# Reordered tail of the block loop (second-to-last block runs its SSM residual before its second feed-forward group), plus retimed start-up loads, idle matmuls and weight folding

A Trainium2 kernel in Tile, reviewed for correctness before it was run.

## The reference

~~~python
import numpy as np
import jax
import jax.numpy as jnp
def _softmax(x, axis=-1):
    return jax.nn.softmax(x, axis=axis)
def _gelu(x):
    return jax.nn.gelu(x, approximate=True)
def _silu(x):
    return jax.nn.silu(x)
def _sigmoid(x):
    return jax.nn.sigmoid(x)
def _layernorm(x, axis=-1, eps=1e-05):
    m = jnp.mean(x, axis=axis, keepdims=True)
    v = jnp.var(x, axis=axis, keepdims=True)
    return (x - m) / jnp.sqrt(v + eps)
def _scatter_add(tgt, idx, src, axis=0):
    return tgt.at[idx].add(src)
def _segment_sum(src, seg, n):
    return jax.ops.segment_sum(src, seg, n)
kernel_name = 'mk_cond_seq_d1_seqx_r2_a9e13e'
def setup_inputs(seed: int=0):
    np.random.seed(seed)
    _w = jnp.asarray
    def _rec_inputs():
        import jax
        import jax.numpy as jnp
        _rk = jax.random.key(seed)
        x = 7.22e-05 + 1 * jax.random.normal(jax.random.fold_in(_rk, 1), (2, 2048, 512), jnp.float32)
        _lenS = 2048 - jax.random.randint(jax.random.fold_in(_rk, 7), (2,), 0, max(1, 2048 // 4) + 1, jnp.int32)
        _lenS2 = 2048 - jax.random.randint(jax.random.fold_in(_rk, 8), (2,), 0, max(1, 2048 // 4) + 1, jnp.int32)
        cond_1024 = 0.0061147 + 1.02565 * jax.random.normal(jax.random.fold_in(_rk, 11), (2, 512), jnp.float32)
        return (x, cond_1024)
    x, cond_1024 = _rec_inputs()
    def _L0_cond_setup():
        import jax, jax.numpy as jnp
        import numpy as np
        DIM = 512
        FF_MULT = 2
        EPS = 1e-06
        def _ln(x):
            mu = jnp.mean(x, axis=-1, keepdims=True)
            var = jnp.mean(jnp.square(x - mu), axis=-1, keepdims=True)
            return (x - mu) * jax.lax.rsqrt(var + EPS)
        key = jax.random.key(seed)
        ks = jax.random.split(key, 12)
        b, n, d = (4, 1024, DIM)
        h = FF_MULT * d
        s = lambda fan_in: 1.0 / np.sqrt(fan_in)
        return {'x': jax.random.normal(ks[0], (b, n, d), jnp.float32), 't': jax.random.normal(ks[1], (b, d), jnp.float32), 'ada_w': jax.random.normal(ks[2], (d, 6 * d), jnp.float32) * s(d), 'ada_b': jnp.zeros((6 * d,), jnp.float32), 'ssm_w1': jax.random.normal(ks[3], (d, d), jnp.float32) * s(d), 'ssm_b1': jnp.zeros((d,), jnp.float32), 'ssm_w2': jax.random.normal(ks[4], (d, d), jnp.float32) * s(d), 'ssm_b2': jnp.zeros((d,), jnp.float32), 'ff_w1': jax.random.normal(ks[5], (d, h), jnp.float32) * s(d), 'ff_b1': jnp.zeros((h,), jnp.float32), 'ff_w2': jax.random.normal(ks[6], (h, d), jnp.float32) * s(h), 'ff_b2': jnp.zeros((d,), jnp.float32)}
    _L0_cond_all = _L0_cond_setup()
    _L0_cond_in = {k: v for k, v in _L0_cond_all.items() if k in ('ada_w', 'ada_b', 'ssm_w1', 'ssm_b1', 'ssm_w2', 'ssm_b2', 'ff_w1', 'ff_b1', 'ff_w2', 'ff_b2')}
    del _L0_cond_all
    return {'x': x, 'cond_1024': cond_1024, 'L0_cond_ada_w': _L0_cond_in['ada_w'], 'L0_cond_ada_b': _L0_cond_in['ada_b'], 'L0_cond_ssm_w1': _L0_cond_in['ssm_w1'], 'L0_cond_ssm_b1': _L0_cond_in['ssm_b1'], 'L0_cond_ssm_w2': _L0_cond_in['ssm_w2'], 'L0_cond_ssm_b2': _L0_cond_in['ssm_b2'], 'L0_cond_ff_w1': _L0_cond_in['ff_w1'], 'L0_cond_ff_b1': _L0_cond_in['ff_b1'], 'L0_cond_ff_w2': _L0_cond_in['ff_w2'], 'L0_cond_ff_b2': _L0_cond_in['ff_b2']}
def reference(x, cond_1024, L0_cond_ada_w, L0_cond_ada_b, L0_cond_ssm_w1, L0_cond_ssm_b1, L0_cond_ssm_w2, L0_cond_ssm_b2, L0_cond_ff_w1, L0_cond_ff_b1, L0_cond_ff_w2, L0_cond_ff_b2):
    import jax
    import jax.numpy as jnp
    def _L0_cond_ref(x, t, ada_w, ada_b, ssm_w1, ssm_b1, ssm_w2, ssm_b2, ff_w1, ff_b1, ff_w2, ff_b2):
        import jax, jax.numpy as jnp
        import numpy as np
        DIM = 512
        FF_MULT = 2
        EPS = 1e-06
        def _ln(x):
            mu = jnp.mean(x, axis=-1, keepdims=True)
            var = jnp.mean(jnp.square(x - mu), axis=-1, keepdims=True)
            return (x - mu) * jax.lax.rsqrt(var + EPS)
        emb = jnp.dot(jax.nn.silu(t), ada_w) + ada_b
        shift_msa, scale_msa, gate_msa, shift_mlp, scale_mlp, gate_mlp = jnp.split(emb, 6, axis=-1)
        norm = _ln(x) * (1.0 + scale_msa[:, None]) + shift_msa[:, None]
        h = jax.nn.gelu(jnp.dot(norm, ssm_w1) + ssm_b1, approximate=False)
        ssm_out = jnp.dot(h, ssm_w2) + ssm_b2
        x = x + gate_msa[:, None] * ssm_out
        norm2 = _ln(x) * (1.0 + scale_mlp[:, None]) + shift_mlp[:, None]
        hf = jax.nn.gelu(jnp.dot(norm2, ff_w1) + ff_b1, approximate=True)
        ff_out = jnp.dot(hf, ff_w2) + ff_b2
        x = x + gate_mlp[:, None] * ff_out
        return x
    x = _L0_cond_ref(x, cond_1024, L0_cond_ada_w, L0_cond_ada_b, L0_cond_ssm_w1, L0_cond_ssm_b1, L0_cond_ssm_w2, L0_cond_ssm_b2, L0_cond_ff_w1, L0_cond_ff_b1, L0_cond_ff_w2, L0_cond_ff_b2)
    return x
_drawn_inputs = setup_inputs
def setup_inputs(seed=0):
    import zlib
    import numpy as np
    out = dict(_drawn_inputs(seed))
    spreads = {'L0_cond_ada_b': (0.0, 0.1),
     'L0_cond_ssm_b1': (0.0, 0.1),
     'L0_cond_ssm_b2': (0.0, 0.1),
     'L0_cond_ff_b1': (0.0, 0.1),
     'L0_cond_ff_b2': (0.0, 0.1)}
    factors = {}
    for name, (base, spread) in spreads.items():
        noise = np.random.default_rng([zlib.crc32(name.encode()), seed]).standard_normal(out[name].shape)
        drawn = base * np.exp(spread * noise) if base else spread * noise
        out[name] = jnp.asarray(drawn.astype(out[name].dtype))
    for name, factor in factors.items():
        out[name] = (out[name] * factor).astype(out[name].dtype)
    return out
~~~

## The kernel before

This version passed the check below.

~~~python
from contextlib import ExitStack
import concourse.bass as bass
import concourse.tile as tile
from concourse import mybir
from concourse._compat import with_exitstack
from concourse.masks import make_identity
F32 = mybir.dt.float32
AF = mybir.ActivationFunctionType
ALU = mybir.AluOpType
EPS = 1e-06
@with_exitstack
def kernel_body(
    ctx: ExitStack,
    tc: tile.TileContext,
    x: bass.AP,
    cond: bass.AP,
    ada_w: bass.AP,
    ada_b: bass.AP,
    w1: bass.AP,
    b1: bass.AP,
    w2: bass.AP,
    b2: bass.AP,
    fw1: bass.AP,
    fb1: bass.AP,
    fw2: bass.AP,
    fb2: bass.AP,
    out: bass.AP,
):
    nc = tc.nc
    P = 128
    B, N, D = x.shape
    H = fw1.shape[1]
    KD = D // P
    KH = H // P
    C = 4
    TB = C * P
    HT = TB // 2
    NBLK = B * N // TB
    PER_B = N // TB
    NADA = ada_w.shape[1] // D
    const = ctx.enter_context(tc.tile_pool(name="const", bufs=1))
    big = ctx.enter_context(tc.tile_pool(name="big", bufs=8))
    sums = ctx.enter_context(tc.tile_pool(name="sums", bufs=5))
    work = ctx.enter_context(tc.tile_pool(name="work", bufs=1))
    small = ctx.enter_context(tc.tile_pool(name="small", bufs=3))
    ps_t = ctx.enter_context(tc.tile_pool(name="ps_t", bufs=2, space=bass.MemoryType.PSUM))
    ps_g = ctx.enter_context(tc.tile_pool(name="ps_g", bufs=2, space=bass.MemoryType.PSUM))
    ctx.enter_context(tc.manual_schedule())
    x_blk = x.flatten_outer_dims().rearrange("(i p c) d -> i p c d", p=P, c=C)
    out_blk = out.flatten_outer_dims().rearrange("(i p c) d -> i p c d", p=P, c=C)
    G = 32
    IDLE = 6
    R_COND, R_ADA = 0, B * KD
    R_B1 = R_ADA + NADA * KD
    R_FB1 = R_B1 + KD
    ROWS = R_FB1 + KH
    def big_tile(name):
        return big.tile([P, KD, D], F32, tag="big", name=name)
    xs = {}
    def load_x(i, pieces=1):
        xs[i] = big_tile(f"x_{i}")
        for s in range(pieces):
            c = slice(s * C // pieces, (s + 1) * C // pieces)
            nc.sync.dma_start(out=xs[i][:, c, :], in_=x_blk[i][:, c, :])
    ada = {}
    def load_ada(g):
        ada[g] = big_tile(f"ada_{g}")
        nc.sync.dma_start(
            out=ada[g], in_=ada_w[:, g * D : (g + 1) * D].rearrange("(k p) n -> p k n", p=P)
        )
    def load_w(name, w, t=None):
        if t is None:
            t = const.tile([P, w.shape[0] // P, w.shape[1]], F32, tag=name, name=name)
        nc.sync.dma_start(out=t, in_=w.rearrange("(k p) n -> p k n", p=P))
        return t
    def load_row(t, row):
        nc.sync.dma_start(out=t, in_=row.unsqueeze(0).to_broadcast([P, D]))
        return t
    rows = const.tile([ROWS, P], F32, tag="rows", name="rows")
    nc.scalar.dma_start(out=rows[R_COND:R_ADA, :], in_=cond.rearrange("b (k p) -> (b k) p", p=P))
    nc.scalar.dma_start(out=rows[R_ADA:R_B1, :], in_=ada_b.rearrange("(k p) -> k p", p=P))
    nc.scalar.dma_start(out=rows[R_B1:R_FB1, :], in_=b1.rearrange("(k p) -> k p", p=P))
    nc.scalar.dma_start(out=rows[R_FB1:ROWS, :], in_=fb1.rearrange("(k p) -> k p", p=P))
    ident = const.tile([P, P], F32, tag="ident", name="ident")
    make_identity(nc, ident)
    load_x(0, 2)
    load_ada(0)
    load_ada(1)
    w1_sb = load_w("w1", w1)
    load_ada(2)
    brows = big_tile("brows")
    nc.gpsimd.memset(brows[:, :2, :], 0.0)
    for n, g in enumerate((2, 5)):
        nc.scalar.dma_start(
            out=brows[:B, n, :], in_=ada_b[g * D : (g + 1) * D].unsqueeze(0).to_broadcast([B, D])
        )
    w2_sb = load_w("w2", w2)
    load_x(1)
    load_ada(3)
    load_ada(4)
    b2_bc = work.tile([P, D], F32, tag="gb", name="gb2_0", bufs=2)
    load_row(b2_bc, b2)
    fw1_sb = load_w("fw1", fw1)
    def ada_rows(g, bias=None, pa=None):
        if pa is None:
            pa = ps_g.tile([P, D], F32, tag="x", name=f"pada_{g}")
        for k in range(KD):
            nc.tensor.matmul(
                pa[k * G : (k + 1) * G, :],
                silu[:, k, :],
                ada[g][:, k, :],
                start=True,
                stop=True,
                tile_position=(0, k * G),
            )
        t = work.tile([P, D], F32, tag="tmp", name=f"adarows_{g}", bufs=4)
        if bias is None:
            nc.scalar.activation(t, pa, AF.Identity)
        else:
            nc.vector.tensor_tensor(t, pa, bias, ALU.add)
        return t
    mods = {}
    def modulation(g0, part, sums_g):
        m = const.tile([P, KD, B], F32, tag=f"mod_{g0}_{part}", name=f"mod_{g0}_{part}")
        pm = ps_t.tile([P, 512], F32, tag="t", name=f"pmod_{g0}_{part}")
        pv = pm[:, : KD * B].rearrange("p (j b) -> p j b", b=B)
        for n in range(KD):
            nc.tensor.matmul(
                pv[:, n, :], sums_g[:, n * P : (n + 1) * P], pick, start=True, stop=True
            )
        bias = colsT[:, R_ADA + (g0 + part) * KD : R_ADA + (g0 + part + 1) * KD]
        nc.vector.tensor_tensor(m, pv, bias.unsqueeze(2).to_broadcast([P, KD, B]), ALU.add)
        mods[g0, part] = m
    gate = {}
    def gates(g, b, sums_g):
        pg = ps_t.tile([P, D], F32, tag="t", name=f"pgate_{g}_{b}")
        nc.tensor.matmul(pg, pick_bc[:, b, :], sums_g, start=True, stop=True)
        gate[g, b] = pg
        if b:
            gate[g, b] = work.tile([P, D], F32, tag="gate", name=f"gate_{g}_{b}", bufs=2)
            nc.scalar.activation(gate[g, b], pg, AF.Identity)
    def quarters(lo, hi, a, b):
        return {"11": lo[:, :, a], "12": hi[:, :, a], "21": lo[:, :, b], "22": hi[:, :, b]}
    def sums_of_first(q, s, eng):
        return [
            lambda: eng.tensor_tensor(s[1], q["11"], q["21"], ALU.subtract),
            lambda: eng.tensor_tensor(q["21"], q["21"], q["22"], ALU.add),
            lambda: eng.tensor_tensor(s[0], q["21"], q["11"], ALU.subtract),
            lambda: eng.tensor_tensor(s[2], q["12"], s[0], ALU.subtract),
        ]
    def sums_of_second(q, s, eng, last=None):
        last = last or eng
        return [
            lambda: eng.tensor_tensor(s[1], q["22"], q["12"], ALU.subtract),
            lambda: eng.tensor_tensor(q["12"], q["12"], q["11"], ALU.subtract),
            lambda: eng.tensor_tensor(s[0], q["22"], q["12"], ALU.subtract),
            lambda: last.tensor_tensor(s[2], q["21"], s[0], ALU.subtract),
        ]
    def first_operands(q, s):
        return {"P1": q["11"], "P2": q["12"], "P3": s[2], "P4": q["22"], "P5": q["21"], "P6": s[0], "P7": s[1]}
    def second_operands(q, s):
        return {"P1": q["11"], "P2": q["21"], "P3": q["22"], "P4": s[2], "P5": q["12"], "P6": s[0], "P7": s[1]}
    def thirds(t):
        return [t[:, j] for j in range(3)]
    def weight_of_first(name, w_sb):
        K, M = w_sb.shape[1], w_sb.shape[2]
        s = thirds(const.tile([P, 3, K // 2, M // 2], F32, tag=f"{name}_s", name=f"{name}_s"))
        lo, hi = w_sb[:, : K // 2, :], w_sb[:, K // 2 :, :]
        q = quarters(lo, hi, slice(0, M // 2), slice(M // 2, M))
        return first_operands(q, s), sums_of_first(q, s, nc.gpsimd)
    w2_s, fw2_s = [
        const.tile([P, 3, w.shape[0] // P // 2, D // 2], F32, tag=f"{n}_s", name=f"{n}_s")
        for n, w in (("w2", w2), ("fw2", fw2))
    ]
    def weight_of_second(w_sb, s, gt, engs):
        K = w_sb.shape[1]
        def fold(k):
            engs[k % len(engs)].tensor_tensor(w_sb[:, k, :], w_sb[:, k, :], gt, ALU.mult)
        ops = [lambda k=k: fold(k) for k in range(K)]
        lo, hi = w_sb[:, : K // 2, :], w_sb[:, K // 2 :, :]
        q = {
            "11": lo[:, :, : D // 2],
            "12": lo[:, :, D // 2 :],
            "21": hi[:, :, : D // 2],
            "22": hi[:, :, D // 2 :],
        }
        s = thirds(s)
        return second_operands(q, s), ops + sums_of_second(q, s, nc.gpsimd)
    Q = P // C
    ORDER = ("P1", "P2", "P6", "P5", "P7", "P3", "P4")
    BANK = {"P1": "y", "P6": "y", "P7": "y", "P4": "y", "P2": "x", "P5": "v", "P3": "v"}
    def group(name, kdim, lhs, rhs, after, hooks, parted=(), order=ORDER):
        ps = {}
        for p in order:
            b = BANK[p]
            fresh = b not in ps
            if fresh:
                ps[b] = ps_g.tile([P, 2, HT], F32, tag=b, name=f"p{b}_{name}")
            for j in range(2):
                for k in range(kdim):
                    nc.tensor.matmul(
                        ps[b][:, j, :],
                        lhs(p, j, k),
                        rhs(p, j, k),
                        start=(fresh and j == 0 and k == 0),
                        stop=(p in ("P2", "P3", "P4") and k == kdim - 1),
                        skip_group_check=True,
                    )
                if p in parted:
                    after(p, ps, slice(j, j + 1))
            if p not in parted:
                after(p, ps, slice(0, 2))
            for op in hooks.get(p, ()):
                op()
    def hook(hooks, places, ops):
        for n, op in enumerate(ops):
            hooks.setdefault(places[min(n, len(places) - 1)], []).append(op)
    def tmp(name):
        return work.tile([P, 2, HT], F32, tag="tmp", name=name, bufs=4)
    class Norm:
        def __init__(self, i, which):
            self.i, self.which, self.name = i, which, f"{which}_{i}"
            self.xn = {}
        def stats(self):
            n = self.name
            self.mv = small.tile([P, C, nc.vector.BN_AGGR_DIM], F32, tag="mv", name=f"mv{n}")
            def op(c):
                st = small.tile([P, nc.vector.BN_STATS_DIM], F32, tag="st", name=f"st{n}_{c}")
                nc.vector.bn_stats(st, xs[self.i][:, c, :])
                nc.vector.bn_aggr(self.mv[:, c, :], st)
            return [lambda c=c: op(c) for c in range(C)]
        def scales(self):
            n, v = self.name, nc.gpsimd
            ve = small.tile([P, C], F32, tag="ve", name=f"ve{n}")
            v.tensor_scalar(ve, self.mv[:, :, 1], EPS, None, ALU.add)
            r = small.tile([P, C], F32, tag="r", name=f"r{n}")
            v.tensor_tensor(r, ve, minus_half, ALU.pow)
            e = small.tile([P, C], F32, tag="e", name=f"e{n}")
            v.tensor_tensor(e, r, r, ALU.mult)
            v.tensor_tensor(e, e, ve, ALU.mult)
            v.tensor_scalar(e, e, -0.5, 1.5, ALU.mult, ALU.add)
            self.rstd = small.tile([P, C], F32, tag="rstd", name=f"rstd{n}")
            v.tensor_tensor(self.rstd, r, e, ALU.mult)
            self.nmr = small.tile([P, C], F32, tag="nmr", name=f"nmr{n}")
            v.tensor_tensor(self.nmr, self.mv[:, :, 0], self.rstd, ALU.mult)
            v.tensor_scalar(self.nmr, self.nmr, -1.0, None, ALU.mult)
        def blocks(self):
            return work.tile([P, C, KD, C, Q], F32, tag="blocks", name=f"blocks{self.name}")
        def normal(self, c, eng=None, on_pe=False):
            if c == 0:
                self.nT = big_tile(f"nT{self.name}")
                self.xn = self.blocks().rearrange("p m k c q -> p m (k c q)") if on_pe else self.nT
            t = self.xn[:, c, :]
            x_c = xs[self.i][:, c, :]
            if eng is None:
                nc.scalar.activation(
                    t, x_c, AF.Identity, bias=self.nmr[:, c : c + 1], scale=self.rstd[:, c : c + 1]
                )
            else:
                eng.tensor_scalar(
                    t, x_c, self.rstd[:, c : c + 1], self.nmr[:, c : c + 1], ALU.mult, ALU.add
                )
        def turn(self, c):
            if c == 0:
                self.bl = self.blocks()
            nc.vector.transpose(
                self.bl[:, :, :, c, :].rearrange("p m k q -> p k m q"),
                self.nT[:, c, :].rearrange("p (k m q) -> p k m q", k=KD, m=C),
            )
        def move(self):
            for a in range(C):
                for m in range(C):
                    nc.sync.dma_start(
                        out=self.nT[m * Q : (m + 1) * Q, a, :],
                        in_=self.bl[a * Q : (a + 1) * Q, m].rearrange("p k c q -> p (k c q)"),
                    )
        def transpose(self, k, pt=None):
            if pt is None:
                pt = ps_t.tile([P, TB], F32, tag="t", name=f"pt{self.name}_{k}")
            for c in range(C):
                nc.tensor.transpose(
                    pt[:, c * P : (c + 1) * P], self.xn[:, c, k * P : (k + 1) * P], ident
                )
            return pt
        def modulate(self, k, pt=None, eng=None):
            b = self.i // PER_B
            g0 = 0 if self.which == 1 else 3
            shift, scale = [mods[g0, part][:, k, b : b + 1] for part in range(2)]
            dst = self.nT.rearrange("p a (k c q) -> p a k c q", k=KD, c=C)[:, :, k]
            src = dst if pt is None else pt.rearrange("p (c a q) -> p a c q", c=C, a=C)
            if pt is None:
                dst = src = self.nT[:, :, k * P : (k + 1) * P]
            if eng is None:
                nc.scalar.activation(dst, src, AF.Identity, bias=shift, scale=scale)
            else:
                eng.tensor_scalar(dst, src, scale, shift, ALU.mult, ALU.add)
        def turned(self, on_dve=()):
            return [
                lambda k=k: self.modulate(k, self.transpose(k), nc.vector if k in on_dve else None)
                for k in range(KD)
            ]
        def moved(self):
            return [lambda k=k: self.modulate(k) for k in range(KD)]
        def summed(self, eng, last=None):
            s = thirds(sums.tile([P, 3, C, KD // 2, HT // C], F32, tag="s", name=f"nS{self.name}"))
            h = self.nT.rearrange("p a (k h r) -> p a k h r", k=KD, h=2)
            lo, hi = h[:, :, : KD // 2], h[:, :, KD // 2 :]
            q = {
                "11": lo[:, :, :, 0],
                "12": lo[:, :, :, 1],
                "21": hi[:, :, :, 0],
                "22": hi[:, :, :, 1],
            }
            self.ops = second_operands(q, s)
            return sums_of_second(q, s, eng, last)
    def hidden(name, rhs, wops, bT, func, lo, hi, g, hooks, order=ORDER):
        m0 = 2 * g
        half = bT.shape[1] // 2
        tmps = {}
        def bias(r):
            cols = bT[:, r * half + m0 : r * half + m0 + 2]
            return cols.unsqueeze(2).to_broadcast([P, 2, HT])
        def act(dst, src, col):
            nc.scalar.activation(dst[:, m0 : m0 + 2, col * HT : (col + 1) * HT], src, func)
        def after(p, ps, _):
            if p == "P1":
                tmps["s1"] = tmp(f"s1{name}")
                nc.vector.tensor_tensor(tmps["s1"], ps["y"], bias(0), ALU.add)
            elif p == "P2":
                nc.vector.tensor_tensor(tmps["s1"], ps["x"], tmps["s1"], ALU.add)
                act(lo, tmps["s1"], 0)
            elif p == "P6":
                tmps["u2"] = tmp(f"u2{name}")
                nc.vector.tensor_tensor(tmps["u2"], ps["y"], bias(0), ALU.add)
            elif p == "P5":
                tmps["s5"] = tmp(f"s5{name}")
                nc.vector.tensor_tensor(tmps["s5"], ps["v"], bias(1), ALU.add)
            elif p == "P7":
                nc.vector.tensor_tensor(tmps["s5"], ps["y"], tmps["s5"], ALU.add)
                act(hi, tmps["s5"], 1)
            elif p == "P3":
                nc.vector.tensor_tensor(tmps["u2"], ps["v"], tmps["u2"], ALU.add)
                act(lo, tmps["u2"], 1)
            else:
                for j in range(2):
                    nc.scalar.activation(
                        hi[:, m0 + j, :HT], ps["y"][:, j, :], func, bias=bT[:, half + m0 + j : half + m0 + j + 1]
                    )
        group(
            name,
            KD // 2,
            lambda p, j, k: wops[p][:, k, (m0 + j) * P : (m0 + j + 1) * P],
            lambda p, j, k: rhs[p][:, :, k, :].rearrange("p a (c q) -> p c a q", q=Q),
            after,
            hooks,
            order=order,
        )
    def residual(name, i, hops, wops, kdim, hooks, last=False, order=ORDER):
        xt = xs[i]
        F = D // 2
        q = {
            "11": xt[:, 0:2, :F],
            "12": xt[:, 0:2, F:],
            "21": xt[:, 2:4, :F],
            "22": xt[:, 2:4, F:],
        }
        dest = {"P1": "11", "P2": "11", "P6": "12", "P5": "22", "P7": "22", "P3": "12", "P4": "21"}
        def after(p, ps, js):
            d = q[dest[p]][:, js]
            nc.vector.tensor_tensor(d, ps[BANK[p]][:, js], d, ALU.add)
            if last and p == "P7":
                nc.sync.dma_start(out=out_blk[i][:, 2:4, F:], in_=xt[:, 2:4, F:])
            if last and p == "P4":
                s = slice(2 + js.start, 2 + js.stop)
                nc.sync.dma_start(out=out_blk[i][:, s, :F], in_=xt[:, s, :F])
        parted = ("P4",) if last else ()
        group(name, kdim, hops, lambda p, j, k: wops[p][:, k, :], after, hooks, parted, order)
    def biases(i, gb):
        return [
            lambda c=c: nc.gpsimd.tensor_tensor(xs[i][:, c, :], xs[i][:, c, :], gb, ALU.add)
            for c in range(C)
        ]
    def gate_bias(gt, row, name):
        t = work.tile([P, D], F32, tag="gb", name=name, bufs=2)
        load_row(t, row)
        nc.gpsimd.tensor_tensor(t, gt, t, ALU.mult)
        return t
    def store(i, half):
        s = slice(half * C // 2, (half + 1) * C // 2)
        nc.sync.dma_start(out=out_blk[i][:, s, :], in_=xs[i][:, s, :])
    class First:
        def __init__(self, i, rhs, hooks, order=ORDER):
            hA = big_tile(f"hA_{i}")
            self.i, self.lo, self.hi = i, hA[:, : KD // 2, :], hA[:, KD // 2 :, :]
            hidden(f"hA_{i}", rhs, w1_ops, b1T, AF.Gelu, self.lo, self.hi, 0, hooks, order)
        def summed(self, eng):
            s = thirds(sums.tile([P, 3, KD // 2, HT], F32, tag="s", name=f"hSA_{self.i}"))
            q = quarters(self.lo, self.hi, slice(0, HT), slice(HT, TB))
            self.ops = first_operands(q, s)
            return sums_of_first(q, s, eng)
        def __call__(self, p, j, k):
            return self.ops[p][:, k, j * P : (j + 1) * P]
    class Second:
        def __init__(self, i):
            self.i, self.lo, self.hi = i, big_tile(f"hClo_{i}"), big_tile(f"hChi_{i}")
            self.parts = {}
        def group(self, g, rhs, hooks):
            hidden(f"hC_{self.i}_{g}", rhs, fw1_ops, fb1T, AF.Gelu_apprx_tanh, self.lo, self.hi, g, hooks)
        def summed(self, g, eng):
            s = thirds(sums.tile([P, 3, 2, HT], F32, tag="s", name=f"hSC_{self.i}_{g}"))
            r = slice(2 * g, 2 * g + 2)
            q = quarters(self.lo[:, r, :], self.hi[:, r, :], slice(0, HT), slice(HT, TB))
            self.parts[g] = first_operands(q, s)
            return sums_of_first(q, s, eng)
        def __call__(self, p, j, k):
            return self.parts[k // 2][p][:, k % 2, j * P : (j + 1) * P]
    def run(ops):
        for op in ops:
            op()
    EARLY, ALL = ("P1", "P2", "P6", "P5", "P7"), ORDER
    FIRST = ("P1", "P2", "P5", "P6", "P7", "P3", "P4")
    n1 = {0: Norm(0, 1), 1: Norm(1, 1)}
    minus_half = const.tile([P, C], F32, tag="minus_half", name="minus_half")
    nc.gpsimd.memset(minus_half, -0.5)
    silu = const.tile([P, KD, G], F32, tag="silu", name="silu")
    nc.gpsimd.memset(silu, 0.0)
    unread = small.tile([P, C], F32, tag="unread", name="unread", bufs=1)
    nc.scalar.activation(unread, minus_half, AF.Silu)
    colsT = const.tile([P, ROWS], F32, tag="colsT", name="colsT")
    pt = ps_t.tile([P, 512], F32, tag="t", name="rowsT")
    b1T = colsT[:, R_B1:R_FB1]
    fb1T = colsT[:, R_FB1:ROWS]
    idle = ps_g.tile([P, C, P], F32, tag="v", name="idle")
    for n in range(IDLE):
        if n == IDLE - 2:
            nc.tensor.transpose(pt[:, :ROWS], rows, ident[:ROWS, :ROWS])
        nc.tensor.matmul(
            idle, ident, ident.unsqueeze(1).to_broadcast([P, C, P]), start=True, stop=True
        )
    run(n1[0].stats())
    n1[0].scales()
    nc.vector.tensor_copy(colsT, pt[:, :ROWS])
    nc.scalar.activation(
        silu[:, :, :B].rearrange("p k b -> p b k"),
        colsT[:, R_COND:R_ADA].rearrange("p (b k) -> p b k", b=B),
        AF.Silu,
    )
    for g in (1, 4):
        rows_g = colsT[:, R_ADA + g * KD : R_ADA + (g + 1) * KD]
        nc.vector.tensor_scalar(rows_g, rows_g, 1.0, None, ALU.add)
    pick = const.tile([P, B], F32, tag="pick", name="pick")
    nc.vector.tensor_reduce(
        pick,
        ident.rearrange("p (k q) -> p q k", q=G)[:, :B, :],
        axis=mybir.AxisListType.X,
        op=ALU.add,
    )
    pick_bc = const.tile([P, B, P], F32, tag="pick_bc", name="pick_bc")
    nc.vector.tensor_copy(pick_bc, pick.unsqueeze(2).to_broadcast([P, B, P]))
    w1_ops, w1_sums = weight_of_first("w1", w1_sb)
    run(w1_sums)
    rows_0 = ada_rows(0)
    for c in range(C):
        n1[0].normal(c, nc.vector if c % 2 else None, on_pe=True)
    modulation(0, 0, rows_0)
    rows_1 = ada_rows(1)
    pts = {}
    def transposed(k):
        pts[k] = n1[0].transpose(k, ps_g.tile([P, TB], F32, tag="yv"[k % 2], name=f"pt1_0_{k}"))
    transposed(0)
    transposed(1)
    modulation(0, 1, rows_1)
    transposed(2)
    transposed(3)
    for k in range(KD):
        n1[0].modulate(k, pts[k], nc.vector if k % 2 else None)
    run(n1[0].summed(nc.vector))
    load_ada(5)
    fw2_sb = load_w("fw2", fw2)
    gb, hA = {2: b2_bc}, {}
    found = {}
    def ssm_gate():
        for b in range(B):
            gates(2, b, found["rows"])
        found["w2"] = weight_of_second(w2_sb, w2_s, gate[2, 0], (nc.vector,))
        nc.vector.tensor_tensor(b2_bc, gate[2, 0], b2_bc, ALU.mult)
    def fold2(lo, hi):
        return [lambda k=k: found["w2"][1][k]() for k in range(lo, hi)]
    hooks = {}
    hook(hooks, ("P2",), [lambda: found.update(rows=ada_rows(2, brows[:, 0, :]))])
    st = n1[1].stats()
    hook(hooks, ("P5",), st[:1])
    hook(hooks, ("P6",), st[1:2] + [ssm_gate] + fold2(0, 2) + biases(0, b2_bc))
    hook(hooks, ("P7",), fold2(2, 8))
    hook(hooks, ("P3",), st[2:])
    hA[0] = First(0, n1[0].ops, hooks, FIRST)
    w2_ops = found["w2"][0]
    hA_sums = hA[0].summed(nc.vector)
    hooks = {}
    hook(hooks, ("P1",), [n1[1].scales] + hA_sums[:2])
    def conditioning():
        rows_3 = ada_rows(3)
        rows_4 = ada_rows(4, pa=ps_t.tile([P, D], F32, tag="t", name="pada_4"))
        for c in range(C):
            n1[1].normal(c, on_pe=True)
        found.update(shift=rows_3, scale=rows_4)
    hook(hooks, ("P2",), hA_sums[2:] + [conditioning])
    hook(hooks, ("P6",), [lambda: modulation(3, 0, found["shift"]), lambda: modulation(3, 1, found["scale"])])
    hook(hooks, ("P7", "P3", "P4"), n1[1].turned())
    n2 = {0: Norm(0, 2)}
    st = n2[0].stats()
    hook(hooks, ("P3",), st[:2])
    residual("oA_0", 0, hA[0], w2_ops, KD // 2, hooks, order=FIRST)
    fw1_ops, fw1_sums = weight_of_first("fw1", fw1_sb)
    run(fw1_sums)
    run(n1[1].summed(nc.vector))
    hooks = {}
    hook(hooks, ("P1",), st[2:] + [n2[0].scales])
    hook(hooks, ("P2",), [lambda c=c: n2[0].normal(c, on_pe=True) for c in range(C)])
    hook(hooks, ("P2",), biases(1, gb[2]))
    hook(hooks, ("P6",), [lambda: found.update(rows=ada_rows(5, brows[:, 1, :]))])
    hook(hooks, ("P3", "P3", "P4", "P4"), n2[0].turned((1, 3)))
    hA[1] = First(1, n1[1].ops, hooks, FIRST)
    def ff_gate():
        for b in reversed(range(B)):
            gates(5, b, found["rows"])
        found["fw2"] = weight_of_second(fw2_sb, fw2_s, gate[5, 0], (nc.vector,))
    n2_sums = n2[0].summed(nc.vector, nc.gpsimd)
    run(n2_sums[:2])
    fb2_bc = work.tile([P, D], F32, tag="gb", name="gb5_0", bufs=2)
    load_row(fb2_bc, fb2)
    load_x(2)
    gb[5] = fb2_bc
    def fold5(lo, hi):
        return [lambda k=k: found["fw2"][1][k]() for k in range(lo, hi)]
    def gb5_0():
        nc.vector.tensor_tensor(fb2_bc, gate[5, 0], fb2_bc, ALU.mult)
    first_hooks = {}
    hook(first_hooks, ("P1",), [ff_gate])
    hook(first_hooks, ("P1", "P2"), n2_sums[2:])
    hook(first_hooks, ("P6", "P5", "P7", "P3"), fold5(0, 4))
    fold = None
    for i in range(NBLK):
        nxt, nx2, last = i + 1 < NBLK, i + 2 < NBLK, i + 1 == NBLK
        if nx2:
            n1[i + 2] = Norm(i + 2, 1)
        hooks = {} if i else first_hooks
        if nxt:
            hook(hooks, EARLY if i else ("P2",), hA[i + 1].summed(nc.gpsimd))
        if nx2:
            hook(hooks, ("P2", "P3", "P4"), n1[i + 2].stats())
        if fold:
            hook(hooks, ("P5", "P7"), fold[:2])
        hC = Second(i)
        hC.group(0, n2[i].ops, hooks)
        hooks = {}
        if nx2:
            hook(hooks, ("P1",), [n1[i + 2].scales])
            hook(hooks, EARLY, [lambda c=c: n1[i + 2].normal(c) for c in range(C)])
            hook(hooks, ("P7", "P3", "P3", "P4"), [lambda c=c: n1[i + 2].turn(c) for c in range(C)])
            hook(hooks, ("P4",), [n1[i + 2].move])
        hook(hooks, EARLY, hC.summed(0, nc.gpsimd))
        if i == 0:
            hook(hooks, ("P1", "P2", "P6", "P5"), fold5(4, 8))
            hook(hooks, ("P7",), fold5(8, 12) + [gb5_0] + biases(0, gb[5]))
        if fold:
            hook(hooks, EARLY, fold[2:6])
        hC.group(1, n2[i].ops, hooks)
        if i == 0:
            fw2_ops = found["fw2"][0]
        hooks = {}
        hook(hooks, EARLY, hC.summed(1, nc.gpsimd))
        if nxt:
            if nx2:
                hook(hooks, ("P7",), n1[i + 2].moved())
            if fold:
                hook(hooks, EARLY, fold[6:8])
                hook(hooks, ("P7",), fold[8:])
            n2[i + 1] = Norm(i + 1, 2)
            hook(hooks, ("P3", "P4"), n2[i + 1].stats())
            residual(f"oA_{i + 1}", i + 1, hA[i + 1], w2_ops, KD // 2, hooks)
        else:
            for p in EARLY:
                run(hooks.get(p, ()))
        fold = None
        hooks = {}
        if nxt:
            hook(hooks, ("P1",), [n2[i + 1].scales] + [lambda c=c: n2[i + 1].normal(c) for c in range(C)])
            hook(hooks, ("P2", "P2", "P6"), [lambda c=c: n2[i + 1].turn(c) for c in range(C)])
            hook(hooks, ("P6",), [n2[i + 1].move])
        if i + 3 < NBLK:
            hook(hooks, ("P6",), [lambda: load_x(i + 3)])
        refold2 = (i + 2) % PER_B == 0 and nx2
        if refold2:
            hook(hooks, ("P1",), [lambda: load_w("w2", w2, w2_sb)])
        if nx2:
            if refold2:
                gb[2] = gate_bias(gate[2, (i + 2) // PER_B], b2, "gb2_1")
            hook(hooks, ("P1", "P2"), n1[i + 2].summed(nc.gpsimd))
            hook(hooks, ("P2", "P6"), biases(i + 2, gb[2]))
        if nxt:
            hook(hooks, ("P3",), n2[i + 1].moved())
        hook(hooks, ("P3",), [lambda: store(i, 0)])
        residual(f"oC_{i}", i, hC, fw2_ops, KH // 2, hooks, last)
        if not last:
            store(i, 1)
        if nxt:
            run(n2[i + 1].summed(nc.gpsimd))
        refold5 = (i + 1) % PER_B == 0 and nxt
        if refold5:
            load_w("fw2", fw2, fw2_sb)
            gb[5] = gate_bias(gate[5, (i + 1) // PER_B], fb2, "gb5_1")
            fw2_ops, fold = weight_of_second(
                fw2_sb, fw2_s, gate[5, (i + 1) // PER_B], (nc.vector,)
            )
        hooks = {}
        if nxt:
            hook(hooks, EARLY, biases(i + 1, gb[5]))
        if refold2:
            w2_ops, w2_fold = weight_of_second(w2_sb, w2_s, gate[2, (i + 2) // PER_B], (nc.gpsimd,))
            hook(hooks, ALL, w2_fold)
        if nx2:
            hA[i + 2] = First(i + 2, n1[i + 2].ops, hooks)
        else:
            for p in ORDER:
                run(hooks.get(p, ()))
_INS = [
    "x",
    "cond_1024",
    "L0_cond_ada_w",
    "L0_cond_ada_b",
    "L0_cond_ssm_w1",
    "L0_cond_ssm_b1",
    "L0_cond_ssm_w2",
    "L0_cond_ssm_b2",
    "L0_cond_ff_w1",
    "L0_cond_ff_b1",
    "L0_cond_ff_w2",
    "L0_cond_ff_b2",
]
_OUTS = [((2, 2048, 512), "float32")]
def kernel(**inputs):
    import numpy as _np
    import concourse.bacc as _bacc
    import concourse.tile as _tile
    from concourse import mybir as _mybir
    from concourse.bass_utils import run_bass_kernel_spmd as _run
    nc = _bacc.Bacc("TRN2", target_bir_lowering=False, num_devices=1)
    arrays, args = {}, []
    for name in _INS:
        a = _np.ascontiguousarray(inputs[name])
        arrays[f"in_{name}_dram"] = a
        args.append(
            nc.dram_tensor(
                f"in_{name}_dram", a.shape, _mybir.dt.from_np(a.dtype), kind="ExternalInput"
            ).ap()
        )
    for i, (shape, dtype) in enumerate(_OUTS):
        dt = _mybir.dt.from_np(_np.dtype(dtype))
        args.append(nc.dram_tensor(f"out_{i}_dram", shape, dt, kind="ExternalOutput").ap())
    with _tile.TileContext(nc) as tc:
        kernel_body(tc, *args)
    r = _run(nc, [arrays], core_ids=[0])
    got = tuple(r.results[0][f"out_{i}_dram"] for i in range(len(_OUTS)))
    return got[0]
~~~

## The change

The change shortens the start and the end of a fused conditional block. At the start it issues one idle matmul fewer, loads the `b2` row earlier, and moves the last `w2` operand sum from the first hidden group into the residual that follows. At the end, in the block that has one successor but not two (`early`), `oA_{i+1}` is issued between the two feed-forward groups. The successor's second norm, its turns and its moves then overlap with group 1, and its modulation and operand sums come sooner. All other blocks keep the old order of the groups through the helpers `second_group`, `ssm_residual` and `norm_2`.

~~~diff
--- before.py
+++ after.py
@@ -48,9 +48,9 @@
     ctx.enter_context(tc.manual_schedule())
     x_blk = x.flatten_outer_dims().rearrange("(i p c) d -> i p c d", p=P, c=C)
     out_blk = out.flatten_outer_dims().rearrange("(i p c) d -> i p c d", p=P, c=C)
     G = 32
-    IDLE = 6
+    IDLE = 5
     R_COND, R_ADA = 0, B * KD
     R_B1 = R_ADA + NADA * KD
     R_FB1 = R_B1 + KD
     ROWS = R_FB1 + KH
@@ -95,12 +95,12 @@
             out=brows[:B, n, :], in_=ada_b[g * D : (g + 1) * D].unsqueeze(0).to_broadcast([B, D])
         )
     w2_sb = load_w("w2", w2)
     load_x(1)
+    b2_bc = work.tile([P, D], F32, tag="gb", name="gb2_0", bufs=2)
+    load_row(b2_bc, b2)
     load_ada(3)
     load_ada(4)
-    b2_bc = work.tile([P, D], F32, tag="gb", name="gb2_0", bufs=2)
-    load_row(b2_bc, b2)
     fw1_sb = load_w("fw1", fw1)
     def ada_rows(g, bias=None, pa=None):
         if pa is None:
             pa = ps_g.tile([P, D], F32, tag="x", name=f"pada_{g}")
@@ -431,9 +431,9 @@
     b1T = colsT[:, R_B1:R_FB1]
     fb1T = colsT[:, R_FB1:ROWS]
     idle = ps_g.tile([P, C, P], F32, tag="v", name="idle")
     for n in range(IDLE):
-        if n == IDLE - 2:
+        if n == IDLE - 1:
             nc.tensor.transpose(pt[:, :ROWS], rows, ident[:ROWS, :ROWS])
         nc.tensor.matmul(
             idle, ident, ident.unsqueeze(1).to_broadcast([P, C, P]), start=True, stop=True
         )
@@ -490,15 +490,15 @@
     hook(hooks, ("P2",), [lambda: found.update(rows=ada_rows(2, brows[:, 0, :]))])
     st = n1[1].stats()
     hook(hooks, ("P5",), st[:1])
     hook(hooks, ("P6",), st[1:2] + [ssm_gate] + fold2(0, 2) + biases(0, b2_bc))
-    hook(hooks, ("P7",), fold2(2, 8))
+    hook(hooks, ("P7",), fold2(2, 7))
     hook(hooks, ("P3",), st[2:])
     hA[0] = First(0, n1[0].ops, hooks, FIRST)
     w2_ops = found["w2"][0]
     hA_sums = hA[0].summed(nc.vector)
     hooks = {}
-    hook(hooks, ("P1",), [n1[1].scales] + hA_sums[:2])
+    hook(hooks, ("P1",), [n1[1].scales] + fold2(7, 8) + hA_sums[:2])
     def conditioning():
         rows_3 = ada_rows(3)
         rows_4 = ada_rows(4, pa=ps_t.tile([P, D], F32, tag="t", name="pada_4"))
         for c in range(C):
@@ -552,43 +552,55 @@
         if fold:
             hook(hooks, ("P5", "P7"), fold[:2])
         hC = Second(i)
         hC.group(0, n2[i].ops, hooks)
-        hooks = {}
-        if nx2:
-            hook(hooks, ("P1",), [n1[i + 2].scales])
-            hook(hooks, EARLY, [lambda c=c: n1[i + 2].normal(c) for c in range(C)])
-            hook(hooks, ("P7", "P3", "P3", "P4"), [lambda c=c: n1[i + 2].turn(c) for c in range(C)])
-            hook(hooks, ("P4",), [n1[i + 2].move])
-        hook(hooks, EARLY, hC.summed(0, nc.gpsimd))
-        if i == 0:
-            hook(hooks, ("P1", "P2", "P6", "P5"), fold5(4, 8))
-            hook(hooks, ("P7",), fold5(8, 12) + [gb5_0] + biases(0, gb[5]))
-        if fold:
-            hook(hooks, EARLY, fold[2:6])
-        hC.group(1, n2[i].ops, hooks)
-        if i == 0:
-            fw2_ops = found["fw2"][0]
-        hooks = {}
-        hook(hooks, EARLY, hC.summed(1, nc.gpsimd))
-        if nxt:
+        def second_group(hooks):
+            if nx2:
+                hook(hooks, ("P1",), [n1[i + 2].scales])
+                hook(hooks, EARLY, [lambda c=c: n1[i + 2].normal(c) for c in range(C)])
+                hook(hooks, ("P7", "P3", "P3", "P4"), [lambda c=c: n1[i + 2].turn(c) for c in range(C)])
+                hook(hooks, ("P4",), [n1[i + 2].move])
+            if i == 0:
+                hook(hooks, ("P1", "P2", "P6", "P5"), fold5(4, 8))
+                hook(hooks, ("P7",), fold5(8, 12) + [gb5_0] + biases(0, gb[5]))
+            if fold:
+                hook(hooks, EARLY, fold[2:6])
+            hC.group(1, n2[i].ops, hooks)
+        def ssm_residual(hooks):
             if nx2:
                 hook(hooks, ("P7",), n1[i + 2].moved())
             if fold:
                 hook(hooks, EARLY, fold[6:8])
                 hook(hooks, ("P7",), fold[8:])
             n2[i + 1] = Norm(i + 1, 2)
             hook(hooks, ("P3", "P4"), n2[i + 1].stats())
             residual(f"oA_{i + 1}", i + 1, hA[i + 1], w2_ops, KD // 2, hooks)
-        else:
+        def norm_2(hooks, turns, then):
+            hook(hooks, ("P1",), [n2[i + 1].scales] + [lambda c=c: n2[i + 1].normal(c) for c in range(C)])
+            hook(hooks, turns, [lambda c=c: n2[i + 1].turn(c) for c in range(C)])
+            hook(hooks, (then,), [n2[i + 1].move])
+        early = nxt and not nx2
+        hooks = {}
+        hook(hooks, EARLY, hC.summed(0, nc.gpsimd))
+        if early:
+            ssm_residual(hooks)
+            hooks = {}
+            norm_2(hooks, ("P6", "P6", "P5", "P7"), "P7")
+        second_group(hooks)
+        if i == 0:
+            fw2_ops = found["fw2"][0]
+        hooks = {}
+        hook(hooks, EARLY, hC.summed(1, nc.gpsimd))
+        if nx2:
+            ssm_residual(hooks)
+            hooks = {}
+        elif not nxt:
             for p in EARLY:
                 run(hooks.get(p, ()))
+            hooks = {}
         fold = None
-        hooks = {}
-        if nxt:
-            hook(hooks, ("P1",), [n2[i + 1].scales] + [lambda c=c: n2[i + 1].normal(c) for c in range(C)])
-            hook(hooks, ("P2", "P2", "P6"), [lambda c=c: n2[i + 1].turn(c) for c in range(C)])
-            hook(hooks, ("P6",), [n2[i + 1].move])
+        if nx2:
+            norm_2(hooks, ("P2", "P2", "P6"), "P6")
         if i + 3 < NBLK:
             hook(hooks, ("P6",), [lambda: load_x(i + 3)])
         refold2 = (i + 2) % PER_B == 0 and nx2
         if refold2:
@@ -598,15 +610,15 @@
                 gb[2] = gate_bias(gate[2, (i + 2) // PER_B], b2, "gb2_1")
             hook(hooks, ("P1", "P2"), n1[i + 2].summed(nc.gpsimd))
             hook(hooks, ("P2", "P6"), biases(i + 2, gb[2]))
         if nxt:
-            hook(hooks, ("P3",), n2[i + 1].moved())
+            hook(hooks, ("P5" if early else "P3",), n2[i + 1].moved())
         hook(hooks, ("P3",), [lambda: store(i, 0)])
         residual(f"oC_{i}", i, hC, fw2_ops, KH // 2, hooks, last)
         if not last:
             store(i, 1)
         if nxt:
-            run(n2[i + 1].summed(nc.gpsimd))
+            run(n2[i + 1].summed(nc.vector if early else nc.gpsimd))
         refold5 = (i + 1) % PER_B == 0 and nxt
         if refold5:
             load_w("fw2", fw2, fw2_sb)
             gb[5] = gate_bias(gate[5, (i + 1) // PER_B], fb2, "gb5_1")
~~~

## The check

The check is the build for the chip, then a run in the instruction-level simulator with its race detector on. The run must end, and the outputs must be finite and agree with the reference within bounds. The ways it can end:

A. it passes
B. a data race: two accesses to the same memory (SBUF, PSUM or DRAM) that nothing orders, a PSUM bank conflict among them
C. a semaphore race: a wait that different increments can meet, or an increment or clear that is not ordered with a wait and can change what the wait sees
D. deadlock or hang: instructions wait on each other for ever, whether the build finds the cycle, the simulator stops, or the run times out
E. NaN or inf turns up in an output or on the way
F. wrong values: finite, but they differ from the reference by more than the check allows
G. a read of memory that was never written or still holds another tile's data, or an access out of bounds
H. the build refuses the kernel: no space, an operand or instruction that the hardware rules do not allow, or a check of the builder such as low-precision accumulation
I. the chip stops the program with an error

## The review, before the run

`NBLK` is 8, so `early = nxt and not nx2` holds only at i = 6. Trips 0 to 5 and trip 7 issue the same groups in the same order as before. That makes trip 6 and the start-up the places to trace.

**Operand sums of `hC`, group 1, trip 6 (least trust).** `hook(hooks, EARLY, hC.summed(1, nc.gpsimd))` places four GpSimd operations on P1, P2, P6 and P5:
- after P1: `s[1] = 11 - 21`
- after P2: `21 = 21 + 22`
- after P6: `s[0] = 21 - 11`
- after P5: `s[2] = 12 - s[0]`

`group` runs `for op in hooks.get(p, ())` only after the matmuls of `p`. In the old version these hooks rode on `oA_7`, a residual that does not read them, so all four were done before `oC_6`. In trip 7, `elif not nxt` runs them directly.

In trip 6 neither `if nx2` nor `elif not nxt` is taken. `hooks` is not reset either, so the four operations ride on `residual(f"oC_{i}", i, hC, ...)`. That residual is their own consumer.

`Second.__call__` returns `self.parts[k // 2][p]`, and `first_operands` gives P6 `s[0]`, P7 `s[1]`, P5 the updated `21` and P3 `s[2]`. With `ORDER` = P1, P2, P6, P5, P7, P3, P4:
- P5 reads `21`, updated after P2: in time.
- P7 reads `s[1]`, written after P1: in time.
- P3 reads `s[2]`, written after P5: in time.
- P6 reads `s[0]`, written after P6: too late.

`kdim` is 4, so for k = 2, 3 and j = 0, 1, four of the eight P6 matmuls read `t[:, 0]` of `hSC_6_1` before any instruction has written it. The tile already has its slot, because `s[1]` was written after P1. The first 2 KiB per partition of that 6 KiB slot still belong to an earlier `sums` tile.

Tile orders accesses as issued. It therefore makes the later write wait for the read and gives the read no writer to wait for. No cycle forms. The slot's earlier writers were already awaited by TensorE when it read the old tile, so a race report is unlikely. A read of bytes that still belong to another tile is the expected stop.

**Sums of group 0, trip 6.** They ride on `oA_7`, which reads `hA[7]` and not `hC`. They are complete before `oC_6`. Safe.

**`hA[7]` sums.** They are hooked on `hC.group(0)` and complete before the moved `oA_7`. `biases(7, gb[2])` ran in trip 5. Safe.

**Norm 2 of block 7.** Stats follow P3 and P4 of `oA_7`, where the chunks are final. The scales and four normals run after P1 of group 1, turns after P6, P6, P5 and P7, and `move` after the last turn on P7. `moved()` comes after P5 of `oC_6`, and the vector sums after the residual. Safe.

**Slots, trip 6.** Big tiles: xs6, xs7, nT2_6, hA_7, hClo and hChi make 6. Then nT2_7 replaces hA_7, still 6 of 8. `sums` peaks at 3 of 5 (nS2_6, hSA_7, hSC_6_0). `blocks` has one user at a time. No slot deadlock.

**Start-up.** `b2_bc` uses tag `gb`, so the order of big tiles is unchanged, and eight first writes fit eight slots. With IDLE = 5 the transpose is issued at n = 4, so `pt` is still written before `tensor_copy(colsT, ...)`. Safe.

**`fold2(7, 8)`.** The `w2` list has 4 folds and 4 sums, so entry 7 is `s[2] = 21 - s[0]`. In `oA_0` only P4 reads it, and P4 is last in `FIRST`. Running after P1 is in time.

**`fold`.** It is None in trip 6, because the refold at i = 3 is consumed at i = 4. The closures run within the same trip, so the `i` they see is right.

**PSUM.** Tags and buffer counts are unchanged: 2 + 6 banks. `start` flags are untouched.

Chances: A 3%, B 4%, C 1%, D 3%, E 3%, F 7%, G 77%, H 1%, I 1%.

Forecast: G

## The result

The version read memory that it had not written, or went out of bounds.

~~~text
RuntimeError: Attempt to read data for sbuf tensor hSC_6_1_3156 (id: 369) accessed memory that's potentially conflicting with
  - hSC_5_1_2729 (line 410, id: 328)
~~~

## The repair

A later version passed the same check. Against the failing version:

~~~diff
--- before.py
+++ after.py
@@ -589,7 +589,7 @@
         if i == 0:
             fw2_ops = found["fw2"][0]
         hooks = {}
-        hook(hooks, EARLY, hC.summed(1, nc.gpsimd))
+        hook(hooks, ("P1", "P1", "P1", "P2") if early else EARLY, hC.summed(1, nc.gpsimd))
         if nx2:
             ssm_residual(hooks)
             hooks = {}
~~~

## Why

**The fault.** The four GpSimd operations that form the sums of `hC` group 1 are placed by `hook(hooks, EARLY, hC.summed(1, nc.gpsimd))`. Before the change, in every trip with a successor, that hook list was handed to `residual(f"oA_{i + 1}", ...)`. This residual does not read the sums, so they were complete before `oC_i`.

After the change the list goes to `ssm_residual(hooks)` only under `if nx2:`. It is run directly only under `elif not nxt:`. With `NBLK` = 8, trip i = 6 has `nxt` true and `nx2` false, so neither branch runs and `hooks` is not cleared. The list reaches `residual(f"oC_{i}", i, hC, fw2_ops, KH // 2, hooks, last)`, which consumes these same sums.

**Order of events.** `group` issues all matmuls of a product and only then runs `for op in hooks.get(p, ())`. `EARLY` puts the operations after P1, P2, P6 and P5:

- `s[1]` is written after P1. P7 reads it, in time.
- `21` is updated after P2. P5 reads it, in time.
- `s[0]` is written after P6. P6 itself reads it, too late.
- `s[2]` is written after P5. P3 reads it, in time.

`first_operands` maps `"P6": s[0]`, and `Second.__call__` takes `self.parts[k // 2]`. With `kdim` = 4, k = 2 and 3 fall in part 1. Over j = 0 and 1, four of the eight P6 matmuls read `s[0]` of `hSC_6_1` before it is written.

The tile already holds a slot, because `s[1]` was its first write. The other bytes of the slot still belong to the previous tile.

**The other tile in the message.** In code order the `sums` tiles from trip 5 on are first written as hSA_6, hSC_5_0, hSC_5_1, nS1_7, nS2_6, hSA_7, hSC_6_0, hSC_6_1. `hSC_6_1` comes five places after `hSC_5_1`. The pool has `bufs=5`, and here `hSC_6_1` got that slot. The tool names exactly this pair.

**The repair.** It changes one line: in trip 6 the places become `("P1", "P1", "P1", "P2")`. `s[1]`, the update of `21`, and `s[0]` now run after P1, and `s[2]` after P2. P6 comes after P2 in `ORDER`, so the write of `s[0]` stands before the matmuls that read it and Tile orders the two.

Updating `21` earlier is safe: among the products only P5 reads `21` and it wants the updated value, and `s[1]`, which wants the old value, is still formed first. This cures the fault and does not merely silence the check: the matmuls now read the intended sums.

The part that matters is moving the third operation ahead of P6; the second, which it depends on, already ran after P2 and only has to stay before the third. Moving `s[2]` from P5 to P2 was not needed for this fault, since P3 comes later in either case. By the code, `("P1", "P2", "P2", "P5")` would also be enough (not run). `else EARLY` leaves the other trips as they were.

The rest of the change has no part in the fault and stands unaltered in the version that passed: `IDLE`, the earlier `b2_bc` load, `fold2(7, 8)`, `norm_2`, the earlier `moved()` and the sums on `nc.vector`.

**Not settled.** The message does not name the reading instruction. That it is a P6 matmul follows from the code, where no other read of `hSC_6_1` precedes its write.

## On a chip

By the code it would do harm: four of the eight P6 matmuls of `oC_6` would multiply by the old `s[0]` of `hSC_5_1`. The wrong product stays in bank `y` through P7 and P4, so three of the four quarters of output block 6 would be finite but wrong, with nothing in the code to report it. This rests on the code alone and was not run on a chip.

## The review in hindsight

The review was right in cause, place and letter. The deciding step was to follow the `hooks` dictionary through the branches for the one trip with `nxt` and not `nx2`: "neither `if nx2` nor `elif not nxt` is taken. `hooks` is not reset either". It then compared each operation's place with the product that reads its result, instead of accepting that `EARLY` was a safe set of places because it had been safe before.

The choice between a cycle, a race and a bad read was also worked out. Tile orders the later write behind the read but has no writer to order the read behind. The slot was taken by the write of `s[1]`, so the unwritten bytes still had an older owner. The review said only "an earlier `sums` tile". Here, counting five tiles back in the order of first writes would have given `hSC_5_1`.

## What to carry to other kernels

When work rides as callbacks on another operation, list for every case of the loop which operation carries it after a reordering, above all the case that no branch of an if/elif takes. If the carrier has become the consumer of that work, compare each callback's place with the step that reads its result; a callback that runs after step P is too late for P. A tile with several parts gets its slot at the first write to any part, so a part read before its own write meets the bytes of an earlier tile, or memory never written.
